# A change to a kernel

A Trainium2 kernel in raw Bass. Each change is traced through the code before it is run; then its result is given, and at the end why.

## The inputs

From the reference program:

~~~python
kernel_name = 'mk_adj_preln_d1_adj_512_47839d'
_drawn_inputs = setup_inputs
def setup_inputs(seed: int = 0):
    np.random.seed(seed)
    _w = jnp.asarray
    def _rec_inputs():
        import jax
        import jax.numpy as jnp
        _gk = jax.random.key(seed)
        x = -0.0005963 + 1.001 * jax.random.normal(jax.random.fold_in(_gk, 1), (6144, 512), jnp.float32)
        _a = jax.random.bernoulli(jax.random.fold_in(_gk, 2), 0.000651042, (6144, 6144))
        _a = jnp.logical_or(_a, jnp.swapaxes(_a, -1, -2))
        _a = jnp.logical_or(_a, jnp.eye(6144, dtype=bool))
        adj = _a.astype(jnp.int32)
        return x, adj
    x, adj = _rec_inputs()
    def _L0_gnn_setup():
        import jax, jax.numpy as jnp
        import numpy as np
        N = 6144
        IN_FEATS = 512
        OUT_FEATS = 64
        NHEADS = 8
        ALPHA = 0.2
        NEG_BIG = -9000000000000000.0
        key = jax.random.key(seed)
        k_x, k_adj, k_w, k_a1, k_a2 = jax.random.split(key, 5)
        x = jax.random.normal(k_x, (N, IN_FEATS), dtype=jnp.float32)
        adj = jax.random.randint(k_adj, (N, N), 0, 2, dtype=jnp.int32)
        gain = 1.414
        bw = gain * np.sqrt(6.0 / (IN_FEATS + OUT_FEATS))
        W = jax.random.uniform(k_w, (NHEADS, IN_FEATS, OUT_FEATS), jnp.float32, -bw, bw)
        ba = gain * np.sqrt(6.0 / (OUT_FEATS + 1))
        a1 = jax.random.uniform(k_a1, (NHEADS, OUT_FEATS), jnp.float32, -ba, ba)
        a2 = jax.random.uniform(k_a2, (NHEADS, OUT_FEATS), jnp.float32, -ba, ba)
        return {'x': x, 'adj': adj, 'W': W, 'a1': a1, 'a2': a2}
    _L0_gnn_all = _L0_gnn_setup()
    _L0_gnn_in = {k: v for k, v in _L0_gnn_all.items() if k in ('W', 'a1', 'a2', )}
    del _L0_gnn_all
    return {
        "x": x,
        "adj": adj,
        "L0_gnn_W": _L0_gnn_in["W"],
        "L0_gnn_a1": _L0_gnn_in["a1"],
        "L0_gnn_a2": _L0_gnn_in["a2"],
    }
def setup_inputs(seed=0):
    import zlib
    import numpy as np
    out = dict(_drawn_inputs(seed))
    spreads = {}
    factors = {}
    for name, (base, spread) in spreads.items():
        noise = np.random.default_rng([zlib.crc32(name.encode()), seed]).standard_normal(out[name].shape)
        drawn = base * np.exp(spread * noise) if base else spread * noise
        out[name] = jnp.asarray(drawn.astype(out[name].dtype))
    for name, factor in factors.items():
        out[name] = (out[name] * factor).astype(out[name].dtype)
    return out
~~~

## The kernel

This version passes the check below. Parts that the changes do not touch are left out, as marked.

~~~python
from contextlib import ExitStack
import concourse.bass as bass
from concourse import mybir
ALU = mybir.AluOpType
ACT = mybir.ActivationFunctionType
AX_X = mybir.AxisListType.X
BF16 = mybir.dt.bfloat16
F16 = mybir.dt.float16
F32 = mybir.dt.float32
I32 = mybir.dt.int32
U32 = mybir.dt.uint32
P = 128
SLOTS = 24
CHUNKS = 10
LAYERS = 3
ALPHA = 0.2
EPS = 1e-5
TINY = 1e-20
BIG = 3e38
EXP_LSB = 23
EXP_MASK = 0x7F800000
def gat_preln_kernel(nc, x, adj, W, a1, a2, out):
    N, D = x.shape
    H, _, F = W.shape
    T = N // P
    KT = D // P
    HF = H * F
    WORDS = 512
    SLICES = N // WORDS
    EDGES = CHUNKS * P
    ROW = HF + H
    XW = SLOTS + H + 1
    GROUP = 3
    BANKS = -(-CHUNKS // GROUP)
    EXPW = P + XW
    assert N % (2 * P) == 0 and D % P == 0 and HF == 512 and SLICES * WORDS == N and GROUP * EXPW <= 512
    table = nc.dram_tensor("node_table", [N, ROW], F32, kind="Internal").ap()
    w_view = W.rearrange("h (k p) f -> p k h f", p=P)
    with ExitStack() as ctx:
        def sb(name, shape, dt):
            return ctx.enter_context(nc.sbuf_tensor(name, shape, dt))
        def sem(name):
            return ctx.enter_context(nc.semaphore(name))
        bank = [ctx.enter_context(nc.psum_tensor(f"bank{i}", [P, 512], F32)) for i in range(8)]
        words_ps, turned_ps, h_ps, s_ps = bank[0:2], bank[2:4], bank[4:6], bank[6:8]
        expand_ps, acc_ps = bank[0:4], bank[4:8]
        ident = sb("ident", [P, P], F32)
        ident_b = sb("ident_b", [P, P], BF16)
        weigh = sb("weigh", [P, SLICES, P], BF16)
        before = sb("before", [P, P], BF16)
        ones_f = sb("ones_f", [P, P], F32)
        ones2 = sb("ones2", [2, P], BF16)
        low_bits = sb("low_bits", [2, WORDS], F32)
        high_bit = sb("high_bit", [2, WORDS], F32)
        column = sb("column", [2, WORDS], BF16)
        edge_no = sb("edge_no", [P, EDGES], F16)
        edge_less_slot = sb("edge_less_slot", [P, CHUNKS, SLOTS], F32)
        w_sb = sb("w_sb", [P, KT, H, F], F32)
        a_sb = sb("a_sb", [P, 2, HF], F32)
        wa = sb("wa", [P, KT, 2 * H], F32)
        eps = sb("eps", [P, 1], F32)
        minus1 = sb("minus1", [P, 1], F32)
        adj_sb = sb("adj_sb", [P, 3, N], I32)
        mask = sb("mask", [P, 2, N], BF16)
        gath = [adj_sb[:, b, 0:CHUNKS * ROW].bitcast(F32).rearrange("p (c w) -> p c w", c=CHUNKS) for b in range(3)]
        mask_flat = mask[:].rearrange("p b n -> p (b n)")
        row_of = [mask_flat[:, b * 2 * CHUNKS * EXPW:(b + 1) * 2 * CHUNKS * EXPW].bitcast(F32)
                  .rearrange("p (c w) -> p c w", c=CHUNKS) for b in range(3)]
# ... lines 69 to 83 left out
        dense.x, dense.out, dense.att, dense.neg_att, dense.exp_att = (dense_tensor(1, HF) for _ in range(5))
# ... lines 85 to 93 left out
        hn_t = sb("hn_t", [P, 2, D], F32)
        row_sb = sb("row_sb", [P, 2, ROW], F32)
        s2_top = sb("s2_top", [P, H], F32)
# ... lines 97 to 110 left out
        s1_all = sb("s1_all", [P, T, H], F32)
# ... lines 112 to 120 left out
        ok = sb("ok", [P, 4], F32)
# ... lines 122 to 126 left out
        verdict = sb("verdict", [P, 1], I32)
# ... lines 128 to 138 left out
        rden = sb("rden", [P, H], F32)
        att = sb("att", [P, 2, HF], F32)
# ... lines 141 to 145 left out
        w_landed, a1_landed, a2_landed = sem("w_landed"), sem("a1_landed"), sem("a2_landed")
        adj_landed = [sem(f"adj_landed{b}") for b in range(3)]
        x_landed = [sem(f"x_landed{b}") for b in range(3)]
        row_stored = [sem(f"row_stored{b}") for b in range(2)]
        mask_done, words_packed, words_read = sem("mask_done"), sem("words_packed"), sem("words_read")
        var_done, std_done, shift_done, hn_done = sem("var_done"), sem("std_done"), sem("shift_done"), sem("hn_done")
        hn_turned, hn_t_done, h_done = sem("hn_turned"), sem("hn_t_done"), sem("h_done")
        h_copied, s_copied = sem("h_copied"), sem("s_copied")
        listed = sem("listed")
        step = sem("step")
        prep_step, prep_pe, prep_ready = sem("prep_step"), sem("prep_pe"), sem("prep_ready")
        gath_zeroed, gather_begun = sem("gath_zeroed"), sem("gather_begun")
        off_done, pick_done, expanded, row_of_done, index_done = (
            sem("off_done"), sem("pick_done"), sem("expanded"), sem("row_of_done"), sem("index_done"))
# ... lines 160 to 163 left out
        att_done, exp_done, res_done, out_done = sem("att_done"), sem("exp_done"), sem("res_done"), sem("out_done")
        out_stored = [sem(f"out_stored{b}") for b in range(2)]
        verdict_step, verdict_pe = sem("verdict_step"), sem("verdict_pe")
# ... lines 167 to 173 left out
        UNROLL = 6
        assert T % UNROLL == 0
        MULT_DVE = 8
        DVE_PARTS = ((0, 4), (4, MULT_DVE))
        LOG_WORDS = WORDS.bit_length() - 1
        DEGREE_READY, DIAG_READY = 3, 25
        def rows(ap, t):
            return ap[bass.ts(t, P), :]
        def each_tile(eng, step, last_lag, least_lag=0):
            for t in range(least_lag, UNROLL):
                step(t // UNROLL, t % UNROLL, lambda k: 0 <= t - k < T)
            with eng.Fori(1, T // UNROLL - 1) as i:
                for r in range(UNROLL):
                    step(i, r, lambda k: True)
            for t in range(T - UNROLL, T + last_lag):
                step(t // UNROLL, t % UNROLL, lambda k: 0 <= t - k < T)
        def landed(i, r, lag, buffers, each=16):
            return each * (i * (UNROLL // buffers) + (r - lag) // buffers + 1)
        block = ctx.enter_context(nc.Block())
        def must_go_dense(eng):
            eng.wait_ge(verdict_step, 3)
            for b in range(2):
                eng.wait_ge(out_stored[b], 16 * (T // 2))
            return eng.value_load(verdict[0:1, 0:1], min_val=0, max_val=P) < P
# ... lines 198 to 205 left out
                after_tile(t)
        def nothing(t):
            pass
        @block.sync
        def _(sp):
            for k in range(KT):
                sp.dma_start(w_sb[:, k], w_view[:, k]).then_inc(w_landed, 16)
            sp.dma_start(a_sb[:, 0, :], a1.rearrange("h f -> (h f)").partition_broadcast(P)).then_inc(a1_landed, 16)
            sp.dma_start(a_sb[:, 1, :], a2.rearrange("h f -> (h f)").partition_broadcast(P)).then_inc(a2_landed, 16)
            def load(i, r, has):
                t = UNROLL * i + r
                if has(3):
                    sp.wait_ge(mask_done, t - 2)
                sp.dma_start(adj_sb[:, r % 3, :], rows(adj, t)).then_inc(adj_landed[r % 3], 16)
                if has(-1):
                    if has(2):
                        sp.wait_ge(hn_done, t - 1)
                    sp.dma_start(x_sb[:, (r + 1) % 3, :], rows(x, t + 1)).then_inc(x_landed[(r + 1) % 3], 16)
# ... lines 224 to 238 left out
            def dense_x(t):
                sp.wait_ge(dense_tile, t + 1)
                sp.sem_inc(dense_begun, 1)
                sp.dma_start(dense.x, rows(x, t)).then_inc(dense_x_landed, 16)
            def dense_load(v, t, second, c):
                sp.wait_ge(dense_free, v + 1)
                sp.sem_inc(dense_begun, 1)
                sp.dma_start(dense.adj, adj[bass.ts(t, P), bass.ts(c, P)]).then_inc(dense_landed, 16)
                sp.dma_start(dense.nodes, rows(table, c)).then_inc(dense_landed, 16)
# ... lines 248 to 256 left out
        def _(pool):
            nc.gpsimd.memset(ones_f[:], 1.0).then_inc(pool_const, 1)
            nc.gpsimd.memset(ones2[:], 1.0).then_inc(pool_const, 1)
            nc.gpsimd.memset(eps[:], EPS).then_inc(pool_const, 1)
            nc.gpsimd.memset(minus1[:], -1.0).then_inc(pool_const, 1)
            nc.gpsimd.memset(s2_top[:], -BIG).then_inc(pool_const, 1)
            nc.gpsimd.iota(low_bits[:], [[0, WORDS // 256], [-1, 256]], base=255, channel_multiplier=0,
                           allow_small_or_imprecise_dtypes=True).then_inc(pool_const, 1)
            nc.gpsimd.iota(high_bit[:], [[-256, WORDS // 256], [0, 256]], base=WORDS - 256, channel_multiplier=0,
                           allow_small_or_imprecise_dtypes=True).then_inc(pool_const, 1)
            nc.gpsimd.iota(edge_no[:], [[1, EDGES]], base=0, channel_multiplier=0,
                           allow_small_or_imprecise_dtypes=True).then_inc(pool_const, 1)
            nc.gpsimd.iota(edge_less_slot[:], [[P, CHUNKS], [-1, SLOTS]], base=0, channel_multiplier=1,
                           allow_small_or_imprecise_dtypes=True).then_inc(pool_const, 1)
            pool.wait_ge(pool_const, 9)
            nc.gpsimd.affine_select(out=ident[:], in_=ones_f[:], compare_op=ALU.is_equal, fill=0.0, base=0,
                                    pattern=[[-1, P]], channel_multiplier=1).then_inc(pool_const, 1)
            nc.gpsimd.affine_select(out=before[:], in_=ones_f[:], compare_op=ALU.is_gt, fill=0.0, base=0,
                                    pattern=[[1, P]], channel_multiplier=-1).then_inc(pool_const, 1)
            def store_row(i, r, has):
                t = UNROLL * i + r
                if has(1):
                    pool.wait_ge(h_copied, t)
                    pool.wait_ge(s_copied, t)
                    b = (r + 1) % 2
                    pool.dma_start(rows(table, t - 1), row_sb[:, b, :]).then_inc(row_stored[b], 16)
            each_tile(pool, store_row, 1)
            pool.wait_ge(prep_ready, 1)
            for b in range(3):
                nc.gpsimd.memset(gath[b], 0.0).then_inc(gath_zeroed, 1)
            pool.wait_ge(gath_zeroed, 3)
            for b in range(2):
                pool.wait_ge(row_stored[b], 16 * (T // 2))
            def gather(i, r, has):
                t = UNROLL * i + r
                pool.wait_ge(index_done, t + 1)
                if has(3):
                    pool.wait_ge(aggregated, t - 2)
                pool.sem_inc(gather_begun, 1)
                for c in range(CHUNKS):
                    nc.gpsimd.indirect_dma_start(
                        gath[r % 3][:, c, :], None, table, bass.IndirectOffsetOnAxis(index[:, r % 2, c:c + 1], 0),
                        bounds_check=N - 1, oob_is_err=False).then_inc(gathered[r % 3], 16)
            each_tile(pool, gather, 0)
        @block.scalar
        def _(act):
            def node_step(i, r, has):
                t = UNROLL * i + r
                if has(0):
                    b = r % 2
                    act.wait_ge(shift_done, t + 1)
                    if has(2):
                        act.wait_ge(hn_turned, t - 1)
                    nc.scalar.activation(hn[:, b, :], x_sb[:, r % 3, :], ACT.Relu, scale=rstd[:, b, :],
                                         bias=shift[:, b, :]).then_inc(hn_done, 1)
                if has(-1):
                    b = (r + 1) % 2
                    act.wait_ge(var_done, t + 2)
                    nc.scalar.activation(std[:, b, :], mean_var[:, b, 1:2], ACT.Sqrt, bias=eps[:]).then_inc(std_done, 1)
                if has(0):
                    act.wait_ge(adj_landed[r % 3], landed(i, r, 0, 3))
                    if has(2):
                        act.wait_ge(words_packed, t - 1)
                    nc.scalar.activation(mask[:, r % 2, :], adj_sb[:, r % 3, :], ACT.Relu,
                                         accum_out=adj_sum[:, bass.ds(t, 1)]).then_inc(mask_done, 1)
                if has(1):
                    b = (r + 1) % 2
                    act.wait_ge(h_done, t)
                    if has(3):
                        act.wait_ge(row_stored[b], landed(i, r, 3, 2))
                    nc.scalar.copy(row_sb[:, b, 0:HF], h_ps[b][:]).then_inc(h_copied, 1)
            act.wait_ge(pool_const, 11)
            act.wait_ge(var_done, 1)
            nc.scalar.activation(std[:, 0, :], mean_var[:, 0, 1:2], ACT.Sqrt, bias=eps[:]).then_inc(std_done, 1)
            each_tile(act, node_step, 1)
            def distances(t, r, used):
                if used:
                    act.wait_ge(pick_done, t - 1)
                nc.scalar.activation(off[:, r % 2, :], edge_no[:], ACT.Abs,
                                     bias=neg_middle[:, bass.ds(t, 1)]).then_inc(off_done, 1)
            def copy_expanded(t, r, used):
                act.wait_ge(expanded, t + 1)
                if used:
                    act.wait_ge(aggregated, t - 2)
                for g in range(BANKS):
                    n = min(GROUP, CHUNKS - g * GROUP)
                    last = nc.scalar.copy(row_of[r % 3][:, g * GROUP:g * GROUP + n, :],
                                          expand_ps[g][:, 0:n * EXPW].rearrange("p (c w) -> p c w", w=EXPW))
                last.then_inc(row_of_done, 1)
            act.wait_ge(prep_ready, 1)
            for t in range(3):
                distances(t, t, t >= 2)
            copy_expanded(0, 0, False)
            def weigh(b, c):
                for head in range(H):
                    piece = gath[b][:, c, head * F:(head + 1) * F]
                    last = nc.scalar.mul(piece, piece, gath[b][:, c, HF + head:HF + head + 1])
                last.then_inc(act_weighted, 1)
            def edge_step(i, r, has):
                t = UNROLL * i + r
                if has(1):
                    b = (r - 1) % 3
                    act.wait_ge(score_done, t)
                    act.wait_ge(gathered[b], landed(i, r, 1, 3, 16 * CHUNKS))
                    nc.scalar.activation(gath[b][:, :, HF:ROW], score[:, (r - 1) % 2], ACT.Exp).then_inc(prob_done, 1)
                    act.wait_ge(prob_done, t)
                    weigh(b, MULT_DVE)
# ... lines 364 to 383 left out
            def dense_exp(v, t, second, c):
                if second:
                    act.wait_ge(dense_arg, t * T + c + 1)
                    nc.scalar.activation(dense.b, dense.b, ACT.Exp).then_inc(dense_exp_done, 1)
            def dense_elu_exp(t):
                act.wait_ge(dense_att, t + 1)
                nc.scalar.activation(dense.exp_att, dense.neg_att, ACT.Exp).then_inc(dense_elu, 1)
            with act.If(must_go_dense(act)):
                all_visits(act, nothing, dense_exp, nothing, dense_elu_exp)
        @block.vector
        def _(dve):
            dve.wait_ge(pool_const, 11)
            nc.vector.tensor_copy(ident_b[:], ident[:]).then_inc(dve_const, 1)
            for j in range(SLICES):
                nc.vector.tensor_scalar(weigh[:, j, :], ident[:], float(WORDS << (SLICES - 1 - j)), None,
                                        ALU.mult).then_inc(dve_const, 1)
            nc.vector.tensor_scalar(low_bits[:], low_bits[:], ident[0:2, 0:1], None, ALU.mult).then_inc(dve_const, 1)
            dve.wait_ge(dve_const, SLICES + 2)
            nc.vector.scalar_tensor_tensor(out=column[:], in0=high_bit[:], scalar=ident[0:2, 1:2], in1=low_bits[:],
                                           op0=ALU.mult, op1=ALU.add).then_inc(dve_const, 1)
            dve.wait_ge(w_landed, 16 * KT)
            dve.wait_ge(a1_landed, 16)
            dve.wait_ge(a2_landed, 16)
            done = SLICES + 3
            for k in range(KT):
                for s in range(2):
                    scratch = hn[:, s, :]
                    nc.vector.tensor_tensor(scratch, w_sb[:, k].rearrange("p h f -> p (h f)"), a_sb[:, s, :],
                                            ALU.mult).then_inc(dve_const, 1)
                    dve.wait_ge(dve_const, done + 1)
                    nc.vector.tensor_reduce(wa[:, k, s * H:(s + 1) * H], scratch.rearrange("p (h f) -> p h f", h=H),
                                            AX_X, ALU.add).then_inc(dve_const, 1)
                    dve.wait_ge(dve_const, done + 2)
                    done += 2
            def settle(n):
                dve.wait_ge(step, n)
                dve.sem_clear(step)
            def statistics(r, landings):
                dve.wait_ge(x_landed[r % 3], landings)
                nc.vector.bn_stats(stats[:, r % 2, :], x_sb[:, r % 3, :]).then_inc(step, 1)
                settle(1)
                nc.vector.bn_aggr(mean_var[:, r % 2, :], stats[:, r % 2, :]).then_inc(var_done, 1)
            def scale_shift(t, r, used):
                b = r % 2
                dve.wait_ge(std_done, t + 1)
                if used:
                    dve.wait_ge(hn_done, t - 1)
                nc.vector.reciprocal(rstd[:, b, :], std[:, b, :]).then_inc(step, 1)
                settle(1)
                nc.vector.scalar_tensor_tensor(out=shift[:, b, :], in0=mean_var[:, b, 0:1], scalar=-1.0,
                                               in1=rstd[:, b, :], op0=ALU.mult, op1=ALU.mult).then_inc(shift_done, 1)
            def extract(t, words):
                nc.vector.max(keys[:, 0:8], words[:]).then_inc(step, 1)
                dve.wait_ge(step, 1)
                nc.vector.match_replace(left1[:], keys[:, 0:8], words[:], 0.0).then_inc(step, 1)
                dve.wait_ge(step, 2)
                dve.sem_inc(words_read, 1)
                nc.vector.max(keys[:, 8:16], left1[:]).then_inc(step, 1)
                dve.wait_ge(step, 3)
                nc.vector.match_replace(left2[:], keys[:, 8:16], left1[:], 0.0).then_inc(step, 1)
                dve.wait_ge(step, 4)
                nc.vector.max(keys[:, 16:24], left2[:]).then_inc(step, 1)
                dve.wait_ge(step, 5)
                exp_bits = lambda ap: ap.bitcast(I32)
                nc.vector.tensor_scalar(exp_bits(high[:, 0, :]), exp_bits(keys[:]), EXP_MASK, None,
                                        ALU.bitwise_and).then_inc(step, 1)
                nc.vector.tensor_copy(keys_i[:], keys[:]).then_inc(step, 1)
                dve.wait_ge(step, 7)
                nc.vector.tensor_tensor(rest[:, 1, :], keys[:], high[:, 0, :], ALU.subtract).then_inc(step, 1)
                nc.vector.tensor_scalar(col_i[:], keys_i[:], WORDS - 1, None, ALU.bitwise_and).then_inc(step, 1)
                dve.wait_ge(step, 9)
                nc.vector.tensor_scalar(exp_bits(high[:, 1, :]), exp_bits(rest[:, 1, :]), EXP_MASK, None,
                                        ALU.bitwise_and).then_inc(step, 1)
                nc.vector.tensor_scalar(col_f[:], col_i[:], float(1 - WORDS * (127 + LOG_WORDS)), None,
                                        ALU.add).then_inc(step, 1)
                dve.wait_ge(step, 11)
                nc.vector.tensor_tensor(rest[:, 2, :], rest[:, 1, :], high[:, 1, :],
                                        ALU.subtract).then_inc(step, 1)
                dve.wait_ge(step, 12)
                nc.vector.tensor_scalar(exp_bits(high[:, 2, :]), exp_bits(rest[:, 2, :]), EXP_MASK, None,
                                        ALU.bitwise_and).then_inc(step, 1)
                dve.wait_ge(step, 13)
                nc.vector.tensor_scalar(expo[:], exp_bits(high[:].rearrange("p l s -> p (l s)")), EXP_LSB, None,
                                        ALU.logical_shift_right).then_inc(step, 1)
                dve.wait_ge(step, 14)
                nc.vector.scalar_tensor_tensor(
                    out=cand[:].rearrange("p (l s) -> p l s", l=LAYERS), in0=expo[:].rearrange("p (l s) -> p l s", l=LAYERS),
                    scalar=float(WORDS), in1=col_f[:, None, :].broadcast_to([P, LAYERS, SLOTS]),
                    op0=ALU.mult, op1=ALU.add).then_inc(step, 1)
                dve.wait_ge(step, 15)
                nc.vector.max(list_sb[:, 0:8], cand[:]).then_inc(step, 1)
                dve.wait_ge(step, 16)
                nc.vector.match_replace(cand1[:], list_sb[:, 0:8], cand[:], -BIG).then_inc(step, 1)
                dve.wait_ge(step, 17)
                nc.vector.max(list_sb[:, 8:16], cand1[:]).then_inc(step, 1)
                dve.wait_ge(step, 18)
                nc.vector.match_replace(cand2[:], list_sb[:, 8:16], cand1[:], -BIG).then_inc(step, 1)
                dve.wait_ge(step, 19)
                nc.vector.max(list_sb[:, 16:24], cand2[:]).then_inc(step, 1)
                settle(20)
                nc.vector.tensor_scalar(lists[:, bass.ds(t, 1), 0:SLOTS], list_sb[:, None, :], 0.0, None,
                                        ALU.max).then_inc(listed, 1)
            def node_step(i, r, has):
                t = UNROLL * i + r
                if has(-1):
                    statistics(r + 1, landed(i, r, -1, 3))
                if has(1):
                    b = (r + 1) % 2
                    dve.wait_ge(words_packed, t)
                    dve.wait_ge(h_done, t)
                    if has(3):
                        dve.wait_ge(row_stored[b], landed(i, r, 3, 2))
                    nc.vector.tensor_copy(row_sb[:, b, HF:ROW], s_ps[b][:, H:2 * H])
                    nc.vector.tensor_copy(s1_all[:, bass.ds(t - 1, 1), :], s_ps[b][:, None, 0:H])
                    if has(2):
                        dve.wait_ge(s_copied, t - 1)
                    nc.vector.tensor_tensor(s2_top[:], s_ps[b][:, H:2 * H], s2_top[:], ALU.max).then_inc(s_copied, 1)
                    extract(t - 1, words_ps[b])
                if has(-1):
                    scale_shift(t + 1, r + 1, has(1))
                if has(0):
                    dve.wait_ge(hn_turned, t + 1)
                    if has(2):
                        dve.wait_ge(h_done, t - 1)
                    nc.vector.tensor_copy(hn_t[:, r % 2, :], turned_ps[r % 2][:]).then_inc(hn_t_done, 1)
            statistics(0, 16)
            scale_shift(0, 0, False)
            each_tile(dve, node_step, 1)
            prepped = [0]
            def link(instruction):
                prepped[0] += 1
                instruction.then_inc(prep_step, 1)
                dve.wait_ge(prep_step, prepped[0])
            every = lambda ap: ap.rearrange("p (t s) -> p t s", t=T)
            whole, low_part = every(prep_a), every(prep_b)
            dve.wait_ge(listed, T)
            dve.wait_ge(mask_done, T)
            dve.wait_ge(s_copied, T)
            positive = whole[:, :, 0:SLOTS].bitcast(F32)
            link(nc.vector.tensor_scalar(positive, lists[:, :, 0:SLOTS], 0.0, None, ALU.is_gt))
            link(nc.vector.tensor_reduce(degree[:], positive, AX_X, ALU.add))
            link(nc.vector.tensor_copy(degree_b[:], degree[:]))
            degree_ready = prepped[0]
            dve.wait_ge(prep_pe, 2)
# ... lines 528 to 575 left out
            def edge_step(i, r, has):
                t = UNROLL * i + r
                if has(1):
# ... lines 579 to 585 left out
                    nc.vector.scalar_tensor_tensor(out=zl[:], in0=z[:], scalar=ALPHA, in1=z[:], op0=ALU.mult,
                                                   op1=ALU.max).then_inc(step, 1)
                    nc.vector.scalar_tensor_tensor(out=zml[:], in0=zmax[:], scalar=ALPHA, in1=zmax[:], op0=ALU.mult,
                                                   op1=ALU.max).then_inc(step, 1)
                    settle(4)
                    if has(3):
# ... lines 592 to 595 left out
                if has(1):
                    dve.wait_ge(prob_done, t)
                    for c0, c1 in DVE_PARTS:
                        piece = gath[b][:, c0:c1, 0:HF].rearrange("p c (h f) -> p c h f", h=H)
                        nc.vector.tensor_tensor(piece, piece, gath[b][:, c0:c1, HF:ROW, None].broadcast_to(
                            [P, c1 - c0, H, F]), ALU.mult).then_inc(weighted, 1)
                if has(2):
                    b = r % 2
                    den_ps = acc_ps[2 * b + 1][:, HF // 2:HF // 2 + H]
                    dve.wait_ge(aggregated, t - 1)
                    nc.vector.tensor_scalar(den_ok[:, bass.ds(t - 2, 1), :], den_ps[:, None, :], TINY, None,
                                            ALU.is_ge).then_inc(step, 1)
                    nc.vector.tensor_scalar(den[:], den_ps, TINY, None, ALU.max).then_inc(step, 1)
                    dve.wait_ge(step, 2)
                    nc.vector.reciprocal(rden[:], den[:]).then_inc(step, 1)
                    settle(3)
                    if has(4):
                        dve.wait_ge(exp_done, t - 3)
                    for half in range(2):
                        last = nc.vector.tensor_tensor(
                            att[:, b, half * (HF // 2):(half + 1) * (HF // 2)].rearrange("p (h f) -> p h f", f=F),
                            acc_ps[2 * b + half][:, 0:HF // 2].rearrange("p (h f) -> p h f", f=F),
                            rden[:, half * (H // 2):(half + 1) * (H // 2), None].broadcast_to([P, H // 2, F]), ALU.mult)
                    last.then_inc(att_done, 1)
                if has(3):
                    b = (r + 1) % 2
                    dve.wait_ge(exp_done, t - 2)
                    dve.wait_ge(x2_landed[r % 3], landed(i, r, 3, 3))
                    if has(4):
                        dve.wait_ge(res_done, t - 3)
                    nc.vector.scalar_tensor_tensor(out=res1[:], in0=exp_att[:, b, :], scalar=1.0, in1=x_sb[:, r % 3, :],
                                                   op0=ALU.min, op1=ALU.add).then_inc(step, 1)
                    settle(1)
                    if has(5):
                        dve.wait_ge(out_done, t - 4)
                    nc.vector.scalar_tensor_tensor(out=res[:, b, :], in0=att[:, b, :], scalar=0.0, in1=res1[:],
                                                   op0=ALU.max, op1=ALU.add).then_inc(res_done, 1)
                if has(-1):
                    used = (gathered[(r - 1) % 3], landed(i, r, 1, 3, 16 * CHUNKS)) if has(1) else None
# ... lines 635 to 639 left out
            each_tile(dve, edge_step, 3)
            dve.wait_ge(att_done, T)
            nc.vector.tensor_reduce(ok[:, 2:3], den_ok[:].rearrange("p t h -> p (t h)"), AX_X,
                                    ALU.min).then_inc(verdict_step, 1)
            dve.wait_ge(verdict_step, 1)
            nc.vector.tensor_reduce(ok[:, 3:4], ok[:, 0:3], AX_X, ALU.min).then_inc(verdict_step, 1)
            dve.wait_ge(verdict_pe, 1)
            nc.vector.tensor_copy(verdict[0:1, :], expand_ps[0][0:1, 0:1]).then_inc(verdict_step, 1)
            def over_nodes(ap):
                return ap[:, :, None].broadcast_to([P, H, P])
            def over_heads(ap):
                return ap[:, None, :].broadcast_to([P, H, P])
            def alone(instruction):
                instruction.then_inc(step, 1)
                settle(1)
            def dense_start(t):
                alone(nc.vector.memset(dense.top, -BIG))
                alone(nc.vector.memset(dense.den, 0.0))
                alone(nc.vector.memset(dense.acc, 0.0))
            def dense_visit(v, t, second, c):
                dve.wait_ge(dense_landed, (v + 1) * 32)
                nc.vector.tensor_tensor(dense.diag, over_heads(ident[:]), over_nodes(dense.nodes[:, HF:ROW]),
                                        ALU.mult).then_inc(dense_diag, 1)
                alone(nc.vector.tensor_scalar(dense.mask, dense.adj, 0.0, None, ALU.is_gt))
                dve.wait_ge(dense_spread, v + 1)
# ... lines 665 to 719 left out
        def _(pe):
            def node_step(i, r, has):
                t = UNROLL * i + r
                if has(1):
                    b = (r + 1) % 2
                    pe.wait_ge(hn_t_done, t)
                    if has(3):
                        pe.wait_ge(h_copied, t - 2)
                        pe.wait_ge(s_copied, t - 2)
                    for k in range(KT):
                        nc.tensor.matmul(h_ps[b][:], hn_t[:, b, k * P:(k + 1) * P],
                                         w_sb[:, k].rearrange("p h f -> p (h f)"), start=(k == 0), stop=(k == KT - 1))
                        last = nc.tensor.matmul(s_ps[b][:, 0:2 * H], hn_t[:, b, k * P:(k + 1) * P],
                                                wa[:, k, :], start=(k == 0), stop=(k == KT - 1))
                    last.then_inc(h_done, 1)
                if has(0):
                    b = r % 2
                    pe.wait_ge(hn_done, t + 1)
                    if has(2):
                        pe.wait_ge(hn_t_done, t - 1)
                    for k in range(KT):
                        last = nc.tensor.transpose(turned_ps[b][:, k * P:(k + 1) * P], hn[:, b, k * P:(k + 1) * P], ident[:])
                    last.then_inc(hn_turned, 1)
                    pe.wait_ge(mask_done, t + 1)
                    if has(2):
                        pe.wait_ge(words_read, t - 1)
                    nc.tensor.matmul(words_ps[b][:], ones2[:], column[:], start=True, stop=False)
                    for j in range(SLICES):
                        last = nc.tensor.matmul(words_ps[b][:], weigh[:, j, :], mask[:, b, j * WORDS:(j + 1) * WORDS],
                                                start=False, stop=(j == SLICES - 1))
                    last.then_inc(words_packed, 1)
            pe.wait_ge(pool_const, 11)
            pe.wait_ge(w_landed, 16 * KT)
            pe.wait_ge(dve_const, SLICES + 3 + 4 * KT)
            each_tile(pe, node_step, 1)
            pe.wait_ge(prep_step, DEGREE_READY)
            nc.tensor.matmul(words_ps[0][:, 0:T], before[:], degree_b[:], start=True, stop=True).then_inc(prep_pe, 1)
            pe.wait_ge(s_copied, T)
            nc.tensor.transpose(words_ps[1][0:H, 0:P], s2_top[:], ident[:]).then_inc(prep_pe, 1)
            pe.wait_ge(prep_step, DIAG_READY)
            nc.tensor.matmul(turned_ps[0][:, 0:H], ones_f[0:H, :], s2_diag[:], start=True, stop=True).then_inc(prep_pe, 1)
            def expand(t, r, used):
                pe.wait_ge(pick_done, t + 1)
                if used:
                    pe.wait_ge(row_of_done, t)
                for c in range(CHUNKS):
                    one_hot = pick[r % 2][:, c * P:(c + 1) * P]
                    to = expand_ps[c // GROUP][:, (c % GROUP) * EXPW:(c % GROUP + 1) * EXPW]
                    nc.tensor.matmul(to[:, 0:P], one_hot, ident_b[:], start=True, stop=True)
                    nc.tensor.matmul(to[:, P:EXPW], one_hot, part[0][:, bass.ds(t, 1), :].rearrange("p a w -> p (a w)"),
                                     start=True, stop=False)
                    nc.tensor.matmul(to[:, P + SLOTS + 1:EXPW], one_hot,
                                     part2[:, bass.ds(t, 1), :].rearrange("p a w -> p (a w)"), start=False, stop=False)
                    last = nc.tensor.matmul(to[:, P:EXPW], one_hot,
                                            part[1][:, bass.ds(t, 1), :].rearrange("p a w -> p (a w)"),
                                            start=False, stop=True)
                last.then_inc(expanded, 1)
            def edge_step(i, r, has):
                t = UNROLL * i + r
                if has(-1):
                    expand(t + 1, r + 1, True)
                if has(1):
                    b, to = (r - 1) % 3, 2 * ((r + 1) % 2)
                    if has(3):
                        pe.wait_ge(att_done, t - 2)
                    first_of = {c0: n for n, (c0, _) in enumerate(DVE_PARTS)}
                    for c in range(CHUNKS):
                        if c in first_of:
                            pe.wait_ge(weighted, len(DVE_PARTS) * (t - 1) + first_of[c] + 1)
                        if c >= MULT_DVE:
                            pe.wait_ge(act_weighted, (CHUNKS - MULT_DVE) * (t - 1) + c - MULT_DVE + 1)
                        one_hot = row_of[b][:, c, 0:P]
                        nc.tensor.matmul(acc_ps[to][:, 0:HF // 2], one_hot, gath[b][:, c, 0:HF // 2],
                                         start=(c == 0), stop=(c == CHUNKS - 1))
                        last = nc.tensor.matmul(acc_ps[to + 1][:, 0:HF // 2 + H], one_hot, gath[b][:, c, HF // 2:ROW],
                                                start=(c == 0), stop=(c == CHUNKS - 1))
                    last.then_inc(aggregated, 1)
            pe.wait_ge(prep_ready, 1)
            expand(0, 0, False)
            each_tile(pe, edge_step, 1)
            pe.wait_ge(verdict_step, 2)
            nc.tensor.matmul(expand_ps[0][0:1, 0:1], ok[:, 3:4], ones_f[:, 0:1], start=True, stop=True).then_inc(verdict_pe, 1)
            def dense_products(v, t, second, c):
                pe.wait_ge(dense_diag, v + 1)
                for half in range(2):
                    last = nc.tensor.matmul(bank[half][:], ones_f[:], dense.diag[:, half * (H // 2):(half + 1) * (H // 2), :]
                                            .rearrange("p h m -> p (h m)"), start=True, stop=True)
                last.then_inc(dense_spread, 1)
                if second:
                    pe.wait_ge(dense_prob, t * T + c + 1)
                    for h in range(H):
                        last = nc.tensor.transpose(bank[2 + h // (H // 2)][:, (h % (H // 2)) * P:(h % (H // 2) + 1) * P],
                                                   dense.b[:, h, :], ident[:])
                    last.then_inc(dense_turned, 1)
                    pe.wait_ge(dense_copied, t * T + c + 1)
                    for h in range(H):
                        last = nc.tensor.matmul(bank[4][:, h * F:(h + 1) * F], dense.diag[:, h, :],
                                                dense.nodes[:, h * F:(h + 1) * F], start=True, stop=True)
                    last.then_inc(dense_summed, 1)
            with pe.If(must_go_dense(pe)):
                all_visits(pe, nothing, dense_products, nothing, nothing)
def kernel(**inputs):
# ... lines 822 to 827 left out
    for name in ("x", "adj", "L0_gnn_W", "L0_gnn_a1", "L0_gnn_a2"):
        a = _np.ascontiguousarray(inputs[name])
        arrays[f"in_{name}"] = a
        args.append(nc.dram_tensor(f"in_{name}", a.shape, _mybir.dt.from_np(a.dtype), kind="ExternalInput").ap())
    out = nc.dram_tensor("out", inputs["x"].shape, _mybir.dt.float32, kind="ExternalOutput").ap()
# ... lines 833 to 836 left out
~~~

## The check

Each version is built for the chip and then run in the instruction-level simulator with its race detector on. The run must end, and the outputs must be finite and agree with the reference within bounds. A version can fail by a data race, a semaphore race, a deadlock, NaN or inf, wrong values, a read of memory that it has not written, or a refusal by the build. The simulator fills memory that was never written with NaN and refuses most reads of bytes that still belong to an earlier tile.

## Change 1, to the kernel above

~~~diff
--- before.py
+++ after.py
@@ -33,17 +33,21 @@
     GROUP = 3
     BANKS = -(-CHUNKS // GROUP)
     EXPW = P + XW
-    assert N % (2 * P) == 0 and D % P == 0 and HF == 512 and SLICES * WORDS == N and GROUP * EXPW <= 512
+    HALF = HF // 2
+    assert N % (2 * P) == 0 and D % P == 0 and BANKS <= 4 and HF == 512 and SLICES * WORDS == N and GROUP * EXPW <= 512
     table = nc.dram_tensor("node_table", [N, ROW], F32, kind="Internal").ap()
-    w_view = W.rearrange("h (k p) f -> p k h f", p=P)
+    w_view = W.rearrange("(s h) (k p) f -> p k s h f", p=P, s=2)
     with ExitStack() as ctx:
         def sb(name, shape, dt):
             return ctx.enter_context(nc.sbuf_tensor(name, shape, dt))
         def sem(name):
             return ctx.enter_context(nc.semaphore(name))
-        bank = [ctx.enter_context(nc.psum_tensor(f"bank{i}", [P, 512], F32)) for i in range(8)]
-        words_ps, turned_ps, h_ps, s_ps = bank[0:2], bank[2:4], bank[4:6], bank[6:8]
-        expand_ps, acc_ps = bank[0:4], bank[4:8]
+        psum = ctx.enter_context(nc.psum_tensor("psum", [P, 8, 512], F32))
+        bank = [psum[:, i, :] for i in range(8)]
+        words_ps, turned_ps = bank[0:2], bank[2:4]
+        h_ps = [psum[:, 4:6, :], psum[:, 6:8, :]]
+        expand_ps = psum[:, 0:BANKS, :]
+        sum_ps = [psum[:, 4:6, :], psum[:, 6:8, :]]
         ident = sb("ident", [P, P], F32)
         ident_b = sb("ident_b", [P, P], BF16)
         weigh = sb("weigh", [P, SLICES, P], BF16)
@@ -55,9 +59,8 @@
         column = sb("column", [2, WORDS], BF16)
         edge_no = sb("edge_no", [P, EDGES], F16)
         edge_less_slot = sb("edge_less_slot", [P, CHUNKS, SLOTS], F32)
-        w_sb = sb("w_sb", [P, KT, H, F], F32)
+        w_sb = sb("w_sb", [P, KT, 2, HALF + H], F32)
         a_sb = sb("a_sb", [P, 2, HF], F32)
-        wa = sb("wa", [P, KT, 2 * H], F32)
         eps = sb("eps", [P, 1], F32)
         minus1 = sb("minus1", [P, 1], F32)
         adj_sb = sb("adj_sb", [P, 3, N], I32)
@@ -150,7 +153,7 @@
         mask_done, words_packed, words_read = sem("mask_done"), sem("words_packed"), sem("words_read")
         var_done, std_done, shift_done, hn_done = sem("var_done"), sem("std_done"), sem("shift_done"), sem("hn_done")
         hn_turned, hn_t_done, h_done = sem("hn_turned"), sem("hn_t_done"), sem("h_done")
-        h_copied, s_copied = sem("h_copied"), sem("s_copied")
+        h_copied, s2_maxed = sem("h_copied"), sem("s2_maxed")
         listed = sem("listed")
         step = sem("step")
         prep_step, prep_pe, prep_ready = sem("prep_step"), sem("prep_pe"), sem("prep_ready")
@@ -209,7 +212,9 @@
         @block.sync
         def _(sp):
             for k in range(KT):
-                sp.dma_start(w_sb[:, k], w_view[:, k]).then_inc(w_landed, 16)
+                for half in range(2):
+                    sp.dma_start(w_sb[:, k, half, 0:HALF].rearrange("p (h f) -> p h f", f=F),
+                                 w_view[:, k, half]).then_inc(w_landed, 16)
             sp.dma_start(a_sb[:, 0, :], a1.rearrange("h f -> (h f)").partition_broadcast(P)).then_inc(a1_landed, 16)
             sp.dma_start(a_sb[:, 1, :], a2.rearrange("h f -> (h f)").partition_broadcast(P)).then_inc(a2_landed, 16)
             def load(i, r, has):
@@ -277,7 +282,6 @@
                 t = UNROLL * i + r
                 if has(1):
                     pool.wait_ge(h_copied, t)
-                    pool.wait_ge(s_copied, t)
                     b = (r + 1) % 2
                     pool.dma_start(rows(table, t - 1), row_sb[:, b, :]).then_inc(row_stored[b], 16)
             each_tile(pool, store_row, 1)
@@ -324,7 +328,11 @@
                     act.wait_ge(h_done, t)
                     if has(3):
                         act.wait_ge(row_stored[b], landed(i, r, 3, 2))
-                    nc.scalar.copy(row_sb[:, b, 0:HF], h_ps[b][:]).then_inc(h_copied, 1)
+                        act.wait_ge(s2_maxed, t - 2)
+                    nc.scalar.copy(s1_all[:, bass.ds(t - 1, 1), :], h_ps[b][:, 0:1, HALF:HALF + H])
+                    nc.scalar.copy(row_sb[:, b, HF:ROW], h_ps[b][:, 1, HALF:HALF + H])
+                    nc.scalar.copy(row_sb[:, b, 0:HF].rearrange("p (s w) -> p s w", s=2),
+                                   h_ps[b][:, :, 0:HALF]).then_inc(h_copied, 1)
             act.wait_ge(pool_const, 11)
             act.wait_ge(var_done, 1)
             nc.scalar.activation(std[:, 0, :], mean_var[:, 0, 1:2], ACT.Sqrt, bias=eps[:]).then_inc(std_done, 1)
@@ -338,10 +346,13 @@
                 act.wait_ge(expanded, t + 1)
                 if used:
                     act.wait_ge(aggregated, t - 2)
-                for g in range(BANKS):
-                    n = min(GROUP, CHUNKS - g * GROUP)
-                    last = nc.scalar.copy(row_of[r % 3][:, g * GROUP:g * GROUP + n, :],
-                                          expand_ps[g][:, 0:n * EXPW].rearrange("p (c w) -> p c w", w=EXPW))
+                full, left = CHUNKS // GROUP, CHUNKS % GROUP
+                wide = lambda ap: ap.rearrange("p g (c w) -> p g c w", w=EXPW)
+                last = nc.scalar.copy(row_of[r % 3][:, 0:full * GROUP, :].rearrange("p (g c) w -> p g c w", g=full),
+                                      wide(expand_ps[:, 0:full, 0:GROUP * EXPW]))
+                if left:
+                    last = nc.scalar.copy(row_of[r % 3][:, full * GROUP:CHUNKS, :],
+                                          wide(expand_ps[:, full:full + 1, 0:left * EXPW])[:, 0])
                 last.then_inc(row_of_done, 1)
             act.wait_ge(prep_ready, 1)
             for t in range(3):
@@ -401,17 +412,18 @@
             dve.wait_ge(dve_const, SLICES + 2)
             nc.vector.scalar_tensor_tensor(out=column[:], in0=high_bit[:], scalar=ident[0:2, 1:2], in1=low_bits[:],
                                            op0=ALU.mult, op1=ALU.add).then_inc(dve_const, 1)
-            dve.wait_ge(w_landed, 16 * KT)
+            dve.wait_ge(w_landed, 16 * 2 * KT)
             dve.wait_ge(a1_landed, 16)
             dve.wait_ge(a2_landed, 16)
             done = SLICES + 3
             for k in range(KT):
                 for s in range(2):
                     scratch = hn[:, s, :]
-                    nc.vector.tensor_tensor(scratch, w_sb[:, k].rearrange("p h f -> p (h f)"), a_sb[:, s, :],
+                    nc.vector.tensor_tensor(scratch.rearrange("p (s w) -> p s w", s=2), w_sb[:, k, :, 0:HALF],
+                                            a_sb[:, s, :].rearrange("p (s w) -> p s w", s=2),
                                             ALU.mult).then_inc(dve_const, 1)
                     dve.wait_ge(dve_const, done + 1)
-                    nc.vector.tensor_reduce(wa[:, k, s * H:(s + 1) * H], scratch.rearrange("p (h f) -> p h f", h=H),
+                    nc.vector.tensor_reduce(w_sb[:, k, s, HALF:HALF + H], scratch.rearrange("p (h f) -> p h f", h=H),
                                             AX_X, ALU.add).then_inc(dve_const, 1)
                     dve.wait_ge(dve_const, done + 2)
                     done += 2
@@ -485,20 +497,18 @@
                                         ALU.max).then_inc(listed, 1)
             def node_step(i, r, has):
                 t = UNROLL * i + r
+                if has(1):
+                    dve.wait_ge(words_packed, t)
                 if has(-1):
                     statistics(r + 1, landed(i, r, -1, 3))
                 if has(1):
                     b = (r + 1) % 2
-                    dve.wait_ge(words_packed, t)
-                    dve.wait_ge(h_done, t)
-                    if has(3):
-                        dve.wait_ge(row_stored[b], landed(i, r, 3, 2))
-                    nc.vector.tensor_copy(row_sb[:, b, HF:ROW], s_ps[b][:, H:2 * H])
-                    nc.vector.tensor_copy(s1_all[:, bass.ds(t - 1, 1), :], s_ps[b][:, None, 0:H])
+                    extract(t - 1, words_ps[b])
+                    dve.wait_ge(h_copied, t)
                     if has(2):
-                        dve.wait_ge(s_copied, t - 1)
-                    nc.vector.tensor_tensor(s2_top[:], s_ps[b][:, H:2 * H], s2_top[:], ALU.max).then_inc(s_copied, 1)
-                    extract(t - 1, words_ps[b])
+                        dve.wait_ge(s2_maxed, t - 1)
+                    nc.vector.tensor_tensor(s2_top[:], row_sb[:, b, HF:ROW], s2_top[:],
+                                            ALU.max).then_inc(s2_maxed, 1)
                 if has(-1):
                     scale_shift(t + 1, r + 1, has(1))
                 if has(0):
@@ -518,7 +528,7 @@
             whole, low_part = every(prep_a), every(prep_b)
             dve.wait_ge(listed, T)
             dve.wait_ge(mask_done, T)
-            dve.wait_ge(s_copied, T)
+            dve.wait_ge(h_copied, T)
             positive = whole[:, :, 0:SLOTS].bitcast(F32)
             link(nc.vector.tensor_scalar(positive, lists[:, :, 0:SLOTS], 0.0, None, ALU.is_gt))
             link(nc.vector.tensor_reduce(degree[:], positive, AX_X, ALU.add))
@@ -601,7 +611,7 @@
                             [P, c1 - c0, H, F]), ALU.mult).then_inc(weighted, 1)
                 if has(2):
                     b = r % 2
-                    den_ps = acc_ps[2 * b + 1][:, HF // 2:HF // 2 + H]
+                    den_ps = sum_ps[b][:, 1, HALF:HALF + H]
                     dve.wait_ge(aggregated, t - 1)
                     nc.vector.tensor_scalar(den_ok[:, bass.ds(t - 2, 1), :], den_ps[:, None, :], TINY, None,
                                             ALU.is_ge).then_inc(step, 1)
@@ -611,12 +621,11 @@
                     settle(3)
                     if has(4):
                         dve.wait_ge(exp_done, t - 3)
-                    for half in range(2):
-                        last = nc.vector.tensor_tensor(
-                            att[:, b, half * (HF // 2):(half + 1) * (HF // 2)].rearrange("p (h f) -> p h f", f=F),
-                            acc_ps[2 * b + half][:, 0:HF // 2].rearrange("p (h f) -> p h f", f=F),
-                            rden[:, half * (H // 2):(half + 1) * (H // 2), None].broadcast_to([P, H // 2, F]), ALU.mult)
-                    last.then_inc(att_done, 1)
+                    heads = lambda ap: ap.rearrange("p s (h f) -> p s h f", f=F)
+                    nc.vector.tensor_tensor(
+                        heads(att[:, b, :].rearrange("p (s w) -> p s w", s=2)), heads(sum_ps[b][:, :, 0:HALF]),
+                        rden[:].rearrange("p (s h) -> p s h", s=2)[:, :, :, None].broadcast_to([P, 2, H // 2, F]),
+                        ALU.mult).then_inc(att_done, 1)
                 if has(3):
                     b = (r + 1) % 2
                     dve.wait_ge(exp_done, t - 2)
@@ -644,7 +653,7 @@
             dve.wait_ge(verdict_step, 1)
             nc.vector.tensor_reduce(ok[:, 3:4], ok[:, 0:3], AX_X, ALU.min).then_inc(verdict_step, 1)
             dve.wait_ge(verdict_pe, 1)
-            nc.vector.tensor_copy(verdict[0:1, :], expand_ps[0][0:1, 0:1]).then_inc(verdict_step, 1)
+            nc.vector.tensor_copy(verdict[0:1, :], expand_ps[0:1, 0, 0:1]).then_inc(verdict_step, 1)
             def over_nodes(ap):
                 return ap[:, :, None].broadcast_to([P, H, P])
             def over_heads(ap):
@@ -725,12 +734,10 @@
                     pe.wait_ge(hn_t_done, t)
                     if has(3):
                         pe.wait_ge(h_copied, t - 2)
-                        pe.wait_ge(s_copied, t - 2)
                     for k in range(KT):
-                        nc.tensor.matmul(h_ps[b][:], hn_t[:, b, k * P:(k + 1) * P],
-                                         w_sb[:, k].rearrange("p h f -> p (h f)"), start=(k == 0), stop=(k == KT - 1))
-                        last = nc.tensor.matmul(s_ps[b][:, 0:2 * H], hn_t[:, b, k * P:(k + 1) * P],
-                                                wa[:, k, :], start=(k == 0), stop=(k == KT - 1))
+                        for half in range(2):
+                            last = nc.tensor.matmul(h_ps[b][:, half, 0:HALF + H], hn_t[:, b, k * P:(k + 1) * P],
+                                                    w_sb[:, k, half, :], start=(k == 0), stop=(k == KT - 1))
                     last.then_inc(h_done, 1)
                 if has(0):
                     b = r % 2
@@ -749,12 +756,12 @@
                                                 start=False, stop=(j == SLICES - 1))
                     last.then_inc(words_packed, 1)
             pe.wait_ge(pool_const, 11)
-            pe.wait_ge(w_landed, 16 * KT)
+            pe.wait_ge(w_landed, 16 * 2 * KT)
             pe.wait_ge(dve_const, SLICES + 3 + 4 * KT)
             each_tile(pe, node_step, 1)
             pe.wait_ge(prep_step, DEGREE_READY)
             nc.tensor.matmul(words_ps[0][:, 0:T], before[:], degree_b[:], start=True, stop=True).then_inc(prep_pe, 1)
-            pe.wait_ge(s_copied, T)
+            pe.wait_ge(s2_maxed, T)
             nc.tensor.transpose(words_ps[1][0:H, 0:P], s2_top[:], ident[:]).then_inc(prep_pe, 1)
             pe.wait_ge(prep_step, DIAG_READY)
             nc.tensor.matmul(turned_ps[0][:, 0:H], ones_f[0:H, :], s2_diag[:], start=True, stop=True).then_inc(prep_pe, 1)
@@ -764,7 +771,7 @@
                     pe.wait_ge(row_of_done, t)
                 for c in range(CHUNKS):
                     one_hot = pick[r % 2][:, c * P:(c + 1) * P]
-                    to = expand_ps[c // GROUP][:, (c % GROUP) * EXPW:(c % GROUP + 1) * EXPW]
+                    to = expand_ps[:, c // GROUP, (c % GROUP) * EXPW:(c % GROUP + 1) * EXPW]
                     nc.tensor.matmul(to[:, 0:P], one_hot, ident_b[:], start=True, stop=True)
                     nc.tensor.matmul(to[:, P:EXPW], one_hot, part[0][:, bass.ds(t, 1), :].rearrange("p a w -> p (a w)"),
                                      start=True, stop=False)
@@ -779,7 +786,7 @@
                 if has(-1):
                     expand(t + 1, r + 1, True)
                 if has(1):
-                    b, to = (r - 1) % 3, 2 * ((r + 1) % 2)
+                    b, to = (r - 1) % 3, sum_ps[(r + 1) % 2]
                     if has(3):
                         pe.wait_ge(att_done, t - 2)
                     first_of = {c0: n for n, (c0, _) in enumerate(DVE_PARTS)}
@@ -789,16 +796,16 @@
                         if c >= MULT_DVE:
                             pe.wait_ge(act_weighted, (CHUNKS - MULT_DVE) * (t - 1) + c - MULT_DVE + 1)
                         one_hot = row_of[b][:, c, 0:P]
-                        nc.tensor.matmul(acc_ps[to][:, 0:HF // 2], one_hot, gath[b][:, c, 0:HF // 2],
+                        nc.tensor.matmul(to[:, 0, 0:HALF], one_hot, gath[b][:, c, 0:HALF],
                                          start=(c == 0), stop=(c == CHUNKS - 1))
-                        last = nc.tensor.matmul(acc_ps[to + 1][:, 0:HF // 2 + H], one_hot, gath[b][:, c, HF // 2:ROW],
+                        last = nc.tensor.matmul(to[:, 1, 0:HALF + H], one_hot, gath[b][:, c, HALF:ROW],
                                                 start=(c == 0), stop=(c == CHUNKS - 1))
                     last.then_inc(aggregated, 1)
             pe.wait_ge(prep_ready, 1)
             expand(0, 0, False)
             each_tile(pe, edge_step, 1)
             pe.wait_ge(verdict_step, 2)
-            nc.tensor.matmul(expand_ps[0][0:1, 0:1], ok[:, 3:4], ones_f[:, 0:1], start=True, stop=True).then_inc(verdict_pe, 1)
+            nc.tensor.matmul(expand_ps[0:1, 0, 0:1], ok[:, 3:4], ones_f[:, 0:1], start=True, stop=True).then_inc(verdict_pe, 1)
             def dense_products(v, t, second, c):
                 pe.wait_ge(dense_diag, v + 1)
                 for half in range(2):
~~~

### Trace

1. Hunks in order.
- `HALF` = 256; `w_view` becomes `p k s h f`.
- Eight PSUM tensors become one `psum` [128, 8, 512]; `h_ps` and `sum_ps` are banks 4:6 and 6:8; `expand_ps` banks 0:4; `s_ps`, `acc_ps` go.
- `w_sb` becomes [128, 4, 2, 264]; `wa` goes.
- `s_copied` becomes `s2_maxed`.
- SP: 8 weight DMAs on `w_landed`.
- Pool `store_row` drops the `s_copied` wait.
- ACT `node_step`: wait on `s2_maxed`, three copies out of `h_ps[b]`.
- ACT `copy_expanded`: two copies instead of four.
- DVE setup: `w_landed` 128; reduce writes `w_sb[:, k, s, 256:264]`.
- DVE `node_step`: `words_packed` wait moved first; copies and `h_done`, `row_stored` waits removed; max reads `row_sb`.
- DVE prep waits `h_copied`.
- DVE `edge_step`: `den_ps` and one 4-D multiply from `sum_ps[b]`.
- `verdict` index.
- PE: matmuls of 264 columns; `w_landed` 128; `s2_maxed` wait; `expand`, sums and verdict re-indexed.

2. Weights. `w_view[:, k, half]` is [128, 4, 64], matching the rearranged destination; half 0 holds heads 0-3. Eight DMAs × 16 = 128, the value DVE and PE wait for. The multiply reads only columns 0:256 of each half, giving `scratch` in `(h f)` order against `a_sb[:, s, :]`. The reduce puts W·a1 behind half 0 and W·a2 behind half 1. Eight multiplies and eight reduces bring `dve_const` to 15 + 16 = 31 = `SLICES + 3 + 4 * KT`, which PE awaits, so columns 256:264 are written before PE reads them.

3. PE node matmuls. For b = 0, half 0 goes to bank 4, half 1 to bank 5; for b = 1, banks 6 and 7. 264 fp32 is 1056 bytes, within a bank. Do the interleaved groups clear each other's bits? The Trainium skill, PSUM — Partial Sum Buffer, states that a first matmul clears only the bank holding its output; each group has its own bank. s1 lands at `[:, 0, 256:264]`, s2 at `[:, 1, 256:264]`, where the ACT copies read them.

4. Reuse of `h_ps[b]`. Only ACT reads it now. At step t PE writes tile t−1 over tile t−3 after `h_copied >= t - 2`. ACT increments at steps 1..48, so count t−2 is reached by tile t−3's third copy. The first two copies carry no increment. The same skill page says ScalarE's queue is strict FIFO, which is a statement about the queue; that completion follows the same order is not spelled out. The earlier copies are 8 columns and the last 512, read from the same banks. This rests on queue order, as do all Pool and DVE waits on `h_copied`.

5. `row_sb[:, b, HF:ROW]`. Writer: ACT at step t, tile t−1, slot (t−1)%2. Earlier readers of tile t−3: the store, covered by `row_stored[b]` at `landed(i, r, 3, 2)` (t = 3: 16·(0+0+1) = 16, tile 0's store), and the DVE max, covered by `s2_maxed >= t - 2` (t = 3: 1, tile 0's max; t = 48: 46, tile 45's max). Readers of tile t−1 wait `h_copied >= t`. The max chain on `s2_top` waits `s2_maxed >= t - 1`, its own previous increment. Both SBUF inputs start at partition 0.

6. Does the moved `words_packed` wait close a cycle? DVE step t needs `words_packed >= t`, from PE step t−1. That needs `hn_t_done >= t-1` (DVE step t−2), `hn_done >= t` (ACT step t−1, needing `shift_done >= t` from DVE step t−2), `mask_done >= t`, and `words_read >= t-2` (DVE step t−2). At t = 1: PE step 0 needs ACT step 0, whose `var_done >= 2` comes from DVE step 0, which has no such wait. All producers lie earlier.

7. DVE's `h_copied >= t` in step t. ACT step t: `shift_done >= t+1` from DVE step t−1; `var_done >= t+2` from `statistics` in DVE step t, issued before the wait; `hn_turned >= t-1`, `words_packed >= t-1` earlier; `h_done >= t` from PE step t, needing `hn_t_done >= t` (DVE step t−1) and `h_copied >= t-2`; `s2_maxed >= t-2` from DVE step t−2. `adj_landed` for tile t: SP waits `mask_done >= t-2`, after `hn_done >= t-2` in its previous step. `x_landed` for tile t+1 needs `hn_done >= t-1`. At t = 48 only `has(1)` parts run: `h_done >= 48`, `s2_maxed >= 46`. The chain has no cycle.

8. Removed DVE waits. `h_done >= t` at DVE step t also preceded the `hn_t` copy, which keeps its own `h_done >= t - 1`; slot t%2 was read for tile t−2 at PE step t−1, count t−1. `statistics` at step t writes `mean_var` slot (t+1)%2, read by ACT's Sqrt for tile t−1, waited on through `std_done >= t` at DVE step t−2. The removed `row_stored` wait guarded a DVE write that no longer exists.

9. `s1_all` is read in prep after `h_copied >= T`. `s2_top` is last written with `s2_maxed` reaching 48; PE waits 48 before the transpose. Whether DVE prep reads `s2_top` directly lies in left-out lines.

10. Node to edge phase. `sum_ps` shares banks 4-7 with `h_ps`. PE's first sum follows `s2_maxed >= 48`, whose max followed `h_copied >= 48`, so ACT's reads are finished.

11. `copy_expanded`: full = 3, left = 1. Source [128, 3, 3, 161] with a bank step of 512, destination chunks 0:9; then bank 3 columns 0:161 to chunk 9. EXPW = 128 + 33 = 161; 483 ≤ 512. PE writes chunk c at bank c//3, so chunk 9 is bank 3, offset 0. The Trainium skill, Advanced Engine Details and Errata, states that trn2 lets one instruction read several PSUM banks. PE's next `expand` waits `row_of_done >= t`, carried by the second copy, after the longer first one in queue order.

12. Sums. PE step t writes tile t−1 into `sum_ps[(r+1)%2]`; DVE step t reads tile t−2 from `sum_ps[r%2]`; both give slot = tile%2. Old `acc_ps[2b]`, `acc_ps[2b+1]` are banks 4+2b, 5+2b, the same. `den_ps` is the second bank at 256:264, from `gath` columns 512:520. The multiply has shapes [128, 2, 4, 64] on all operands, one PSUM input, head 4s+h scaled by `rden[4s+h]`. One `att_done` increment per tile remains, so `att_done >= t - 2` and `>= T` hold.

13. One PSUM tensor of 8 × 2 KiB = 16 KiB per partition fills PSUM exactly. Concurrent engine accesses stay on distinct banks: ACT on `h_ps[b]` while PE writes the other pair, DVE on banks 0-3. The verdict write and read both address bank 0, element 0. `bank[i]` are now views; their uses in `dense_visit` are left out and are not guessed at. SBUF is unchanged: `w_sb` 8448 bytes against 8192 + 256.

14. Weighing. No printed line gives a cycle, wrong index or unguarded access. The riskiest new access is ACT's write of `row_sb[:, b, HF:ROW]`, closed by `act.wait_ge(s2_maxed, t - 2)` and `row_stored`, and read under `h_copied`, which rests on ScalarE queue order. The forecast is a pass.

Verdict before the run: it passes the check (chance of passing: 77 in 100).

### Result

The version passed the check.

## Why change 1 passed

A near version failed with a data race:

~~~text
PsumBankConflict: PSUM bank conflict (core 0): DVE READ(psum) and the earlier Activation READ(psum) both use PSUM bank 5, partitions 0-31, and nothing orders them: the earlier instruction is Activation instruction #8 and engine DVE is only synchronized with Activation instructions through #4.
Prior Instruction I-1238 : ACT TensorCopy wait:S[h_done]>=1 out=[dt.float32@row_sb_set:[[1040, 128], [1, 512]]] in=[dt.float32@psum_set+2048:[[4096, 128], [512, 2], [1, 256]]]  update:S[h_copied]++1
Current Instruction I-2312 : DVE TensorCopy wait:S[h_done]>=1 out=[dt.float32@row_sb_set+512:[[1040, 128], [1, 8]]] in=[dt.float32@psum_set+2816:[[4096, 128], [1, 8]]] 
~~~

From that version to this one (the hunks that bear on the fault; 5 others are left out):

~~~diff
--- before.py
+++ after.py
@@ -330,4 +329,7 @@
                     if has(3):
                         act.wait_ge(row_stored[b], landed(i, r, 3, 2))
+                        act.wait_ge(s2_maxed, t - 2)
+                    nc.scalar.copy(s1_all[:, bass.ds(t - 1, 1), :], h_ps[b][:, 0:1, HALF:HALF + H])
+                    nc.scalar.copy(row_sb[:, b, HF:ROW], h_ps[b][:, 1, HALF:HALF + H])
                     nc.scalar.copy(row_sb[:, b, 0:HF].rearrange("p (s w) -> p s w", s=2),
                                    h_ps[b][:, :, 0:HALF]).then_inc(h_copied, 1)
@@ -503,13 +505,9 @@
                     b = (r + 1) % 2
                     extract(t - 1, words_ps[b])
-                    dve.wait_ge(h_done, t)
-                    if has(3):
-                        dve.wait_ge(row_stored[b], landed(i, r, 3, 2))
-                    nc.vector.tensor_copy(row_sb[:, b, HF:ROW], h_ps[b][:, 1, HALF:HALF + H])
-                    nc.vector.tensor_copy(s1_all[:, bass.ds(t - 1, 1), :], h_ps[b][:, 0:1, HALF:HALF + H])
+                    dve.wait_ge(h_copied, t)
                     if has(2):
-                        dve.wait_ge(s_copied, t - 1)
-                    nc.vector.tensor_tensor(s2_top[:], h_ps[b][:, 1, HALF:HALF + H], s2_top[:],
-                                            ALU.max).then_inc(s_copied, 1)
+                        dve.wait_ge(s2_maxed, t - 1)
+                    nc.vector.tensor_tensor(s2_top[:], row_sb[:, b, HF:ROW], s2_top[:],
+                                            ALU.max).then_inc(s2_maxed, 1)
                 if has(-1):
                     scale_shift(t + 1, r + 1, has(1))
~~~

The change folds the s1 and s2 columns into the banks that hold h. In the kernel above, DVE read `s_ps` in banks 6-7 and ACT read `h_ps` in banks 4-5, so separate banks kept them apart. Now bank 5 holds the second half of h in its columns 0:256 and s2 in its columns 256:264.

The near version left DVE's `tensor_copy(row_sb[:, b, HF:ROW], h_ps[b][:, 1, HALF:HALF + H])` in place. Neither engine waited for the other's read: both instructions in the message wait on `h_done`. I-1238 reads from `psum_set+2048` with a step of 512, banks 4 and 5. I-2312 reads at `psum_set+2816`: 5·512 + 256, bank 5, column 256.

The rule comes from the Trainium skill, PSUM — Partial Sum Buffer: two engines on one bank and quadrant at once collide, read against read and at disjoint columns included. The message agrees.

This version makes ACT the sole reader of `h_ps[b]`. DVE takes s2 from SBUF, `row_sb[:, b, HF:ROW]`, after `dve.wait_ge(h_copied, t)`. The new reuse hazard is closed by `act.wait_ge(s2_maxed, t - 2)`. The simulator accepted the increment on the last of three ACT copies; the chip was not run.

The trace in hindsight. Step 4 decided it with "Only ACT reads it now", and step 13 confirmed distinct banks; neither named a read-against-read collision as the risk avoided. Recounted, the SBUF bytes of step 13 and the `std_done >= t` wait of step 8 both hold. The doubt in steps 4 and 11 about ScalarE completion order is settled for the simulator alone. Steps 9 and 13 left `s2_top` and `bank[i]` uses in left-out lines open.

To carry over. When results read by different engines are packed into one PSUM bank, list every engine that reads each bank and check that a semaphore orders them, reads against reads included, or that one engine alone reads the bank.
